# A change to a kernel

A Trainium2 kernel in Tile. Each change is traced through the code before it is run; then its result is given, and at the end why.

## The inputs

From the reference program:

~~~python
kernel_name = 'mk_cond_seq_d2_seqx_r2_6e005e'
~~~

The reference program's inputs, by name, type and shape:

~~~text
x: float32 [2, 2048, 512]
cond_1024: float32 [2, 512]
mask_BxSxSx11_ik0: int32 [2, 2048, 2048, 11]
L0_cond_Wq: float32 [512, 512]
L0_cond_bq: float32 [512]
L0_cond_Wk: float32 [512, 512]
L0_cond_bk: float32 [512]
L0_cond_Wv: float32 [512, 512]
L0_cond_bv: float32 [512]
L0_cond_Wo: float32 [512, 512]
L0_cond_bo: float32 [512]
L0_cond_Wln1: float32 [512, 1024]
L0_cond_bln1: float32 [1024]
L0_cond_Wln2: float32 [512, 1024]
L0_cond_bln2: float32 [1024]
L0_cond_W1: float32 [512, 2048]
L0_cond_b1: float32 [2048]
L0_cond_W2: float32 [2048, 512]
L0_cond_b2: float32 [512]
L1_cond_W_self: float32 [512, 1024]
L1_cond_b_self: float32 [512]
L1_cond_w_bias: float32 [11]
L1_cond_b_bias: float32 []
L1_cond_Wq: float32 [2, 512, 512]
L1_cond_bq: float32 [2, 512]
L1_cond_Wk: float32 [2, 512, 512]
L1_cond_bk: float32 [2, 512]
L1_cond_Wout: float32 [2, 16, 32, 512]
L1_cond_bout: float32 [2, 512]
~~~

## The kernel

This version passes the check below. Parts that the changes do not touch are left out, as marked.

~~~python
import math
from collections import deque
from contextlib import ExitStack, contextmanager
import concourse.bass as bass
import concourse.tile as tile
from concourse import mybir
from concourse.bass import ds, ts
from concourse.masks import make_identity
from concourse._compat import with_exitstack
F32 = mybir.dt.float32
F32R = mybir.dt.float32r
F16 = mybir.dt.float16
# ... lines 13 to 17 left out
PSUM = bass.MemoryType.PSUM
DRAM = bass.MemoryType.DRAM
P = 128
B, S, D = 2, 2048, 512
KC = D // P
H, HD = 16, 32
# ... lines 24 to 26 left out
NT = S // P
TB = 512
NTB = S // TB
# ... lines 30 to 33 left out
HM = H * M
NR = 4 * M
SCALE = 1.0 / math.sqrt(HD)
# ... lines 37 to 40 left out
EQ = 4
# ... lines 42 to 82 left out
        self.tile, self.writes, self.reads, self.all = tile, [], [], set()
        self.before = last.all if last is not None else ()
class Order:
# ... lines 86 to 91 left out
        self.tc, self.on, self.gate = tc, False, None
# ... lines 93 to 114 left out
        c, op.after = cost(engine, name, outs[0], ins, kw)
# ... lines 116 to 161 left out
    def flush(self):
# ... lines 163 to 187 left out
        while len(done) < len(self.ops):
            best = None
            for e, f in self.free.items():
# ... lines 191 to 194 left out
                if pend[e] and (not at or min(at) > pend[e][0][0]):
                    r = max(f, pend[e][0][0])
                    while pend[e] and pend[e][0][0] <= r + AHEAD:
                        r1, i, op = heapq.heappop(pend[e])
# ... lines 199 to 230 left out
        for op in done:
# ... lines 232 to 238 left out
            if op.behind is not None and op.engine == "POOL":
# ... lines 240 to 248 left out
def kind(engine, name, args, ins):
    if engine == "PE":
        wide = ins[0].dtype not in (F16, BF16)
        return F32 if wide else SHORT if math.prod(c for _, c in args[0].ap[1:]) < 128 else HALF
    if engine == "ACT" and name == "activation":
        f = args[2]
        return None if f in (AF.Identity, AF.Relu, AF.Square) else f
    return None
def shares_port(engine, name, out, ins, kw):
# ... lines 258 to 264 left out
    if name in ("tensor_copy", "tensor_scalar") and len(ours) == 1:
        return getattr(out.tensor, "space", None) != PSUM and kw.get("accum_out") is None
    return len(ours) > 1
def cost(engine, name, out, ins, kw):
# ... lines 269 to 274 left out
        after = total / row * (9 + row / 24.5) / 16
# ... lines 276 to 278 left out
    psum = any(getattr(a.tensor, "space", None) == PSUM for a in ins)
# ... lines 280 to 283 left out
    if engine == "ACT":
        return (52 if psum else 93) + 0.8325 * n + 93 * min(pointers, 1), 0.0
# ... lines 286 to 288 left out
    fast = name in ("tensor_copy", "tensor_scalar", "memset") and not psum
# ... lines 290 to 298 left out
class Slots:
    def __init__(self, order, pool, plan):
        self.order, self.pool, self.plan, self.turn = order, pool, plan, {}
    def __call__(self, tag, shape, dtype, name):
        ring = self.plan.get(tag, [tag])
        i = self.turn[tag] = self.turn.get(tag, -1) + 1
        slot = ring[i % len(ring)]
# ... lines 306 to 308 left out
def places():
    w = lambda *ranges: [f"w{i}" for a, b in ranges for i in range(a, b)]
    h = lambda *ranges: [f"h{i}" for a, b in ranges for i in range(a, b)]
    el = [f"el{i}" for i in range(4)]
    q = [f"q{i}" for i in range(3)]
    plan = {
# ... lines 315 to 318 left out
        "squares": ["l0"], "g_c": ["l1"], "g_b": ["l2"], "w2": ["vf0", "ab0", "el0", "el1"],
        "bnd": ["h9"], "mag": ["el3"], "part": ["eh2"], "mod_row": ["w9"],
        "va": w((2, 4), (0, 2)), "va_rest": ["l2", "l3"], "el": el,
        "ab": ["ab0", "ab1"], "sums": ["l0"], "os": ["l4", "l5"],
        "vs": w((4, 5)), "bv": ["vf1"], "bo": w((6, 7)), "qk2": w((15, 17)), "u2": ["h9"],
        "wg": w((5, 7)), "x": w((7, 9)), "uf": ["l1"], "ep": ["ep0", "ep1"],
        "m2": ["m2_0", "m2_1"], "m1": ["m1_0", "m1_1"], "tr": ["tr_0", "tr_1"],
        "m3": ["m3_0", "m3_1"], "mv": ["mv_0", "mv_1"], "rstd": ["rstd_0", "rstd_1"],
        "bn": ["bn_0", "bn_1"],
        "wo": [f"v{i}" for i in range(4)], "xr": ["vf0", "vf1"], "xr_a": ["vf0", "vf1"] + h((4, 6)), "ob": ["h8", "h9"],
# ... lines 329 to 334 stand in the diff
        "wbl": ["l0"], "ai": ["l1", "vf0", "vf1"], "af": ["l2"], "cv": ["l3"], "lab1": ["l4", "l5", "l6", "l7"],
        "cvt": ["v3"], "oo": ["v2"],
# ... lines 337 to 344 stand in the diff
@with_exitstack
def transformer_then_graph_attention(
    ctx, tc, x, condT, mask, Wq, bqC, Wk, bkC, Wv, bv, Wo, bo, Wln1, bln1C, Wln2, bln2C,
    W1, b1C, W2, b2, WselfN, WselfT, bselfC, brows, wbias, bbias, gWqT, gbqC, gWkT, gbkC,
    gWoutT, kmask, gmask, out,
):
    nc = tc.nc
    const = ctx.enter_context(tc.tile_pool(name="const", bufs=1))
    dram = ctx.enter_context(tc.tile_pool(name="dram", bufs=1, space=DRAM))
    sb_pool = ctx.enter_context(tc.tile_pool(name="slots", bufs=1))
    ps_pool = ctx.enter_context(tc.tile_pool(name="banks", bufs=1, space=PSUM))
    ident = const.tile([P, P], F32, name="ident", tag="ident")
    make_identity(nc, ident)
    order = Order(tc)
    T, V, A, G, Q = (Engine(order, n, e) for n, e in (
        ("PE", nc.tensor), ("DVE", nc.vector), ("ACT", nc.scalar), ("POOL", nc.gpsimd),
        ("SP", nc.sync)))
    sb = Slots(order, sb_pool, places())
    bank = Slots(order, ps_pool, {
        "up": ["s0", "s1", "s2", "av", "misc"], "late": ["av", "misc"], "st": ["s0", "s1", "s2"], "mx0": ["x0", "x1"],
        "mx1": ["x2"], "ph": ["x1", "x2", "av"], "gs": ["misc", "s0", "s1"], "gp": ["s2", "x0"],
        "pg": ["x1", "x2", "av"]})
    def fixed(shape, name, dtype=F32):
        return const.tile(shape, dtype, name=name, tag=name)
    def load(t, src):
        Q.dma_start(out=t, in_=src)
        return t
    def copy(eng, dst, src):
        if eng is A:
            A.copy(dst, src)
        elif eng is G:
            G.tensor_scalar(dst, src, 1.0, 0.0, ALU.mult, ALU.add)
        else:
            V.tensor_copy(dst, src)
    def split(hi, lo, src, eh, el):
        copy(eh, hi, src)
        el.tensor_tensor(lo, src, hi if hi.dtype == F16 else hi.bitcast(F32), ALU.subtract)
    def mm3(acc, lh, ll, rh, rl, start, stop):
        T.matmul(acc, lhsT=lh, rhs=rh, start=start, stop=False)
        T.matmul(acc, lhsT=lh, rhs=rl, start=False, stop=False)
        T.matmul(acc, lhsT=ll, rhs=rh, start=False, stop=stop)
    kpf = lambda w: w.rearrange("(k p) f -> p k f", p=P)
    eps = fixed([P, 1], "eps")
    G.memset(eps, EPS)
    mods = fixed([P, 2, 2 * KC, B], "mods")
    qb_c = fixed([P, B, KC, 2], "qb_c")
    gsum = fixed([P, B * NT], "gsum")
    qk_dram = [[dram.tile([2, D, S], F16, name=f"qk_{b}_{w}", tag=f"qk_{b}_{w}")
                for w in range(2)] for b in range(B)]
    ud_dram = [dram.tile([2, D, S // 2], F16, name=f"ud_{b}", tag=f"ud_{b}") for b in range(B)]
    h_dram = [[dram.tile([2, KC, P, TB], F32, name=f"h_{b}_{tb}", tag=f"h_{b}_{tb}")
               for tb in range(NTB)] for b in range(1)]
    v_dram = [dram.tile([S, H * VC], F16, name=f"v_{b}", tag=f"v_{b}") for b in range(B)]
    o_dram = [[dram.tile([S, P], F32, name=f"o_{b}_{g}", tag=f"o_{b}_{g}")
# ... lines 399 to 404 stand in the diff
    vmul_dram = dram.tile([1, D], F32, name="vmul_row", tag="vmul_row")
    cond_dram = dram.tile([B, D], F32, name="cond_row", tag="cond_row")
    row_dram = [dram.tile([P, 32], F16, name=f"row_{n}", tag=f"row_{n}") for n in range(4)]
    def load_x(b, tb, tag):
        return [load(sb(tag, [P, 2, D], F32, f"x_{b}_{tb}_{i}"),
                     x[b, tb * TB + i * TB // 2:tb * TB + (i + 1) * TB // 2, :]
                     .rearrange("(t p) f -> p t f", p=P)) for i in range(2)]
    order.on = True
    cond_t = load(fixed([P, KC, B], "cond_t"), condT)
    bln = [load(fixed([P, 2 * KC], f"bln{i}"), bc) for i, bc in enumerate((bln1C, bln2C))]
    bqk = fixed([P, 2, KC], "bqk")
    for i, src in enumerate((bqC, bkC)):
        load(bqk[:, i], src)
    x_first = [load_x(0, 0, "x_a")]
    w_ln = sb("raw", [P, KC, 2, D], F32, "w_ln")
    for k in range(KC):
        load(w_ln[:, k], Wln1[ts(k, P), :].rearrange("p (h f) -> p h f", h=2))
# ... lines 422 to 424 left out
    def load_qk(i, cols):
        for n, src in enumerate((Wq, Wk)):
            load(w_qk[i][:, n], kpf(src)[:, :, cols])
# ... lines 428 to 430 left out
    w_vr = load(sb("raw", [P, KC, D], F32, "w_v"), kpf(Wv))
    bv_b = load(sb("bv", [P, D], F32, "bv_b"), bv.partition_broadcast(P))
    x_first.append(load_x(0, 1, "x_a"))
    load_qk(1, slice(P, D))
    b1_c = load(fixed([P, NFC], "b1_c"), b1C)
    def modulation(i, oc, w, pm):
        for k in range(KC):
            T.matmul(pm[:, 0:B], lhsT=w(k), rhs=cond_t[:, k, :], start=(k == 0),
                     stop=(k == KC - 1))
        yield
        V.tensor_scalar(mods[:, i, oc, :], pm[:, 0:B], bln[i][:, oc:oc + 1],
# ... lines 442 to 454 left out
    for k in range(KC):
        for i in range(2):
            T.matmul(pr[i][0:B, :], lhsT=cond_t[:, k, :], rhs=w_ln[:, k, i, :], start=(k == 0),
                     stop=(k == KC - 1))
    mod_row = sb("mod_row", [B, 2, D], F32, "mod_row")
    A.copy(mod_row[:, 0], pr[0][0:B, :])
    V.tensor_copy(mod_row[:, 1], pr[1][0:B, :])
    pm = up()
    for oc in range(2 * KC):
        T.transpose(pm[:, oc * B:(oc + 1) * B], mod_row[:, oc // KC, ts(oc % KC, P)],
                    ident[0:B, 0:B])
    V.tensor_tensor(mods[:, 0], pm[:, 0:2 * KC * B].rearrange("p (o b) -> p o b", b=B),
                    bln[0].unsqueeze(2).to_broadcast([P, 2 * KC, B]), ALU.add)
    V.tensor_scalar(mods[:, 0, 0:KC], mods[:, 0, 0:KC], 1.0, None, ALU.add)
    squares = sb("squares", [P, 2 * KC * B], F32, "squares")
    V.tensor_tensor(squares, mods[:, 0].rearrange("p o b -> p (o b)"),
                    mods[:, 0].rearrange("p o b -> p (o b)"), ALU.mult)
# ... lines 472 to 479 left out
    def balance(g0, g1):
        bound = up()
        for g in range(g0, g1):
            w2 = sb("w2", [P, 2, KC, P], BF16, f"w2_{g}")
            A.activation(w2, raw_qk(g), AF.Square)
            for n in range(2):
                for k in range(KC):
                    T.matmul(bound[:, n * KC + g:n * KC + g + 1], lhsT=w2[:, n, k, :],
# ... lines 488 to 490 left out
        A.activation(bnd, bound[:, 0:2 * KC].rearrange("p (n g) -> p n g", n=2)[:, :, gs], AF.Sqrt,
                     scale=1024.0)
# ... lines 493 to 496 left out
        A.activation(mag[:, 1], mag[:, 0], AF.Sqrt)
# ... lines 498 to 503 left out
    def split_weights(n, g, tag):
        t = sb(tag, [P, 2, KC, P], F32R, f"w{n}_{g}")
        for i in range(2):
            k2 = slice(2 * i, 2 * i + 2)
            split(t[:, 0, k2], t[:, 1, k2], raw_qk(g)[:, n, k2], A, V if g == 0 and n else G)
        return t
    def store_weights(n, g, t):
        Q.dma_start(out=w_dram[n][g], in_=t.bitcast(F32).rearrange("p v k c -> p (v k c)"))
    w_first = [split_weights(n, 0, "wg_a") for n in range(2)]
    w_v, vmul = [], []
    def value_weights():
        bound = up()
        for i in range(2):
            w2 = sb("w2", [P, 2, D], BF16, f"w2_v{i}")
            A.activation(w2, w_vr[:, 2 * i:2 * i + 2], AF.Square)
            for k in range(2):
                T.matmul(bound, lhsT=g_b[:, 2 * i + k, :], rhs=w2[:, k, :], start=(i + k == 0),
                         stop=(i + k == 2))
        bnd = sb("bnd", [P, D], F32, "bnd")
        A.activation(bnd, bound, AF.Sqrt, scale=1024.0)
# ... lines 524 to 527 left out
        part = sb("part", [P, 2, D], I32, "part")
        V.tensor_scalar(part[:, 0], bnd.bitcast(I32), 0x7F800000, None, ALU.bitwise_and)
        V.tensor_scalar(part[:, 1], bnd.bitcast(I32), 0x7F800000, 0x7F800000, ALU.bitwise_xor,
                        ALU.bitwise_and)
        V.tensor_scalar(mag, part[:, 0].bitcast(F32), 2.0 ** -14, None, ALU.mult)
        Q.dma_start(out=vmul_dram, in_=mag[0:1])
        vmul.append(load(fixed([P, KC], "vmul"), vmul_dram.rearrange("o (g p) -> p (o g)", p=P)))
        V.tensor_scalar(bnd, part[:, 1].bitcast(F32), 2.0 ** 13, None, ALU.mult)
        V.tensor_tensor(bv_b, bv_b, bnd, ALU.mult)
        for v in range(2):
            w_v.append([sb("wv", [P, 2, D], F32R, f"wv_{v}_{i}") for i in range(2)])
        for k in range(KC):
            V.tensor_tensor(w_vr[:, k], w_vr[:, k], bnd, ALU.mult)
            split(w_v[0][k // 2][:, k % 2], w_v[1][k // 2][:, k % 2], w_vr[:, k], A, G)
# ... lines 542 to 548 left out
                yield
    def statistics(src, n, name, mv=None, rs=None):
        mv = sb("mv", [P, n, 2], F32, f"mv_{name}") if mv is None else mv
        rs = sb("rstd", [P, n], F32, f"rs_{name}") if rs is None else rs
        for i in range(n):
            st = sb("bn", [P, 6], F32, f"st_{name}_{i}")
            V.bn_stats(st, src(i))
            V.bn_aggr(mv[:, i, :], st)
            yield mv, rs
        A.activation(rs, mv[:, :, 1], AF.Sqrt, bias=eps)
# ... lines 559 to 565 stand in the diff
        else:
            mv, rs = stats
# ... lines 568 to 576 stand in the diff
            A.activation(pt, pt, AF.Identity, bias=mods[:, ln, KC + c, b:b + 1],
                         scale=mods[:, ln, c, b:b + 1])
            split(hi(c), lo(c), pt, A, V)
            yield HOLD if c == 0 else None
    whole, kept = [], {}
    def features(b, tb, p, name):
        if p:
            whole[:] = [sb(f"h{v}1", [P, KC, TB], F32R, f"h{v}_{b}_{tb}") for v in "hl"]
            return [[t[:, c] for c in range(KC)] for t in whole]
        return [[sb(f"h{v}{p}", [P, TB], F32R, f"h{v}_{b}_{tb}_{c}{name}") for c in range(KC)]
                for v in "hl"]
    def first_norm(b, tb, ps, xt, fast, to, stats=None):
        to[b, tb] = features(b, tb, tb % 2 if fast else 0, "")
        hi, lo = to[b, tb]
        yield from norm_block(ps, xt, 0, b, f"a{b}_{tb}", lambda c: hi[c], lambda c: lo[c],
                              stats)
        for v in range(2 if b == 0 else 0):
            if fast and tb % 2:
                Q.dma_start(out=h_dram[b][tb][v].rearrange("c p t -> p c t"), in_=whole[v].bitcast(F32))
            else:
                for c in range(KC):
                    Q.dma_start(out=h_dram[b][tb][v, c], in_=to[b, tb][v][c].bitcast(F32))
    def reload(b, tb, to, name):
        to[b, tb] = features(b, tb, 0, name)
        for c in range(KC):
            for v in range(2):
                Q.dma_start(out=to[b, tb][v][c].bitcast(F32), in_=h_dram[b][tb][v, c])
    def project(b, tb, ps, hi, lo, fast, groups=range(NG), values=True):
# ... lines 605 to 608 left out
        def product(operands):
# ... lines 610 to 612 left out
            pp = ps()
            for k in range(KC):
                lh, ll, rh, rl = operands(k)
                for v, (a, c) in enumerate(((lh, rh), (lh, rl), (ll, rh))):
                    T.matmul(pp, lhsT=a, rhs=c, start=(k == 0 and v == 0),
# ... lines 618 to 623 left out
        def scaled(w, g, pp):
            A.activation(pp, pp, AF.Identity, bias=bqk[:, w, g:g + 1], scale=qk_scale[:, w, g:g + 1])
        def finish_q(g, pp, dst):
            scaled(0, g, pp)
            o2 = sb("qk2", [P, 2, TB], F16, f"q2_{b}_{tb}_{g}")
            def one():
                split(o2[:, 0, :], o2[:, 1, :], pp, A, V)
                Q.dma_start(out=dst, in_=o2)
            side.append(one)
        def finish_k(g, pp, dst):
# ... lines 634 to 638 left out
            def one():
                A.copy(k1, first)
                split(o2[:, 0, :], o2[:, 1, :], pp, A, V)
                Q.dma_start(out=dst, in_=o2)
            def two():
                V.tensor_tensor(second, second, k1, ALU.subtract)
            def three():
                split(u2[:, 0], u2[:, 1], second, A, V)
                Q.dma_start(out=ud_dram[b][:, ts(g, P), ts(tb, TB // 2)]
                            .rearrange("v p t -> p v t"), in_=u2)
            side.extend((one, two, three))
        for g in groups:
            for w in range(2):
                if fast:
                    wg = w_first[w]
                else:
                    if len(groups) > 1 or (w, g) not in kept:
                        wg = kept[w, g] = sb("wg", [P, 2, KC, P], F32R, f"wg_{b}_{tb}_{g}_{w}")
                        Q.dma_start(out=wg.bitcast(F32).rearrange("p v k c -> p (v k c)"),
# ... lines 658 to 660 left out
                for pp in product(lambda k: (wgh[k], wgl[k], hi[k], lo[k])):
                    yield
                dst = qk_dram[b][w][:, ts(g, P), ts(tb, TB)].rearrange("v p t -> p v t")
                (finish_k if w else finish_q)(g, pp, dst)
                yield
        def finish_v(t, pp):
            vs = sb("vs_a" if fast else "vs", [P, H, VC], F16, f"vs_{b}_{tb}_{t}")
            v3 = pp.rearrange("p (h d) -> p h d", d=HD)
            def high():
                copy(A, vs[:, :, 1:1 + HD], v3)
                G.memset(vs[:, :, 0:1], 1.0)
            def low():
                V.tensor_tensor(vs[:, :, 1 + HD:VC], v3, vs[:, :, 1:1 + HD], ALU.subtract)
                Q.dma_start(out=v_dram[b][tb * TB + t * P:tb * TB + (t + 1) * P, :],
                            in_=vs.rearrange("p h c -> p (h c)"))
            side.extend((high, low))
        for t in range(4 if values else 0):
            for pp in product(lambda k: (hi[k][:, ts(t, P)], lo[k][:, ts(t, P)],
# ... lines 679 to 712 left out
    es, ehs, els, parts, ends = [], [], {}, {}, []
    def put(dst, src, low):
        for v, part in enumerate((0, 1, 0) if low == 1 else (0, 0, 1)):
# ... lines 716 to 740 left out
        T.matmul(mxs[m, c], lhsT=qst[n % 2][0:3 * HD, t // 8, t % 8 // 4, ts(t % 4, P)],
                 rhs=ust[0][:, n % 2, half] if c else kst[n % 3][0:3 * HD, half, :, 0:TB // 2],
                 start=True, stop=True)
# ... lines 744 to 752 left out
        V.tensor_tensor_reduce(out=sums, in0=mxs.pop((m, 0)), in1=mxs.pop(m), scale=1.0,
                               scalar=-3.4e38, op0=ALU.add, op1=ALU.max,
                               accum_out=m2s[n][:, t, half:half + 1])
# ... lines 756 to 760 left out
        A.activation(m3, m1, AF.Identity, bias=top_c, scale=-1.0 / ONE)
# ... lines 762 to 766 left out
        Q.dma_start(out=rd, in_=tr)
        Q.dma_start(out=qst[n % 2][3 * HD:KS, j].rearrange("v i t -> v (i t)")
                    .rearrange("v (j a c) -> v j a c", a=4, c=32),
                    in_=rd.rearrange("(a v j) c -> v j a c", a=4, v=4)[0:2])
# ... lines 771 to 773 left out
        T.matmul(sts[i], lhsT=kst[n % 3][:, kt // 8, kt % 8 // 4, ts(kt % 4, P)],
                 rhs=qst[n % 2][:, qb // 2, qb % 2], start=True, stop=True)
# ... lines 776 to 779 left out
    def exponents(i):
# ... lines 781 to 788 left out
        gates[u] = A.activation(es[u // EQ % 3][:, u % EQ, ts(i % 2, TB)], sts.pop(i), AF.Exp,
                                scale=SCALE)
# ... lines 791 to 795 left out
        G.dma_start(out=eh[:, 0:n], in_=e[:, 0:n])
    def low_parts(u):
# ... lines 798 to 801 left out
        el = els[u] = sb("el", [P, 2 * TB], F16, f"el_{u}")
# ... lines 803 to 805 left out
    def add(av, n, kt, hi, lo, start=False, stop=False):
# ... lines 807 to 829 left out
    def weigh(u):
# ... lines 831 to 837 left out
        eh, el = ehs[u // EQ % 3][:, u % EQ], els.pop(u)
# ... lines 839 to 847 left out
    def weighed(n, qb, av):
# ... lines 849 to 919 left out
    def output(ps, b, groups, bo_b, tail=""):
        ng = len(groups)
        def loaded(t):
            i, r = b * NTB + t // 4, ts(t % 4, P)
            ob = sb("ob" + tail, [P, ng, P], F32, f"ob_{b}_{groups[0]}_{t}")
            for k, g in enumerate(groups):
                Q.dma_start(out=ob[:, k, :], in_=o_dram[b][g][ts(t, P), :])
            xr = sb("xr" if b else "xr_a", [P, D], F32, f"xr_{b}_{groups[0]}_{t}")
            Q.dma_start(out=xr, in_=x[b, ts(t, P), :] if 0 in groups else x1_dram[i][r, :])
            return ob, xr
        new = loaded(0)
        yield
        for t in range(NT):
            i, r = b * NTB + t // 4, ts(t % 4, P)
            ob, xr = new
            pt = ps()
            for k in range(ng):
                T.transpose(pt[:, ts(k, P)], ob[:, k, :], ident)
            if 0 in groups:
                G.tensor_tensor(xr, xr, bo_b, ALU.add)
            pv = pt[:, 0:ng * P].rearrange("p (g t) -> p g t", g=ng)
            o2 = sb("oo2" + tail, [P, 2, ng, P], F32R, f"oo2_{b}_{groups[0]}_{t}")
            A.copy(o2[:, 0], pv)
            V.tensor_tensor(o2[:, 1], pv, o2[:, 0].bitcast(F32), ALU.subtract)
            if t + 1 < NT:
                new = loaded(t + 1)
            yield
            pp = ps()
# ... lines 948 to 953 left out
            Q.dma_start(out=x1_dram[i][r, :], in_=xr)
            yield
    def later_setup(ps):
        for oc in range(2 * KC):
            w = load(sb("ob", [P, KC, P], F32, f"wln2_{oc}"), kpf(Wln2)[:, :, ts(oc, P)])
            yield
            yield from modulation(1, oc, lambda k: w[:, k, :], ps())
        bself_c = load(fixed([P, KC], "bself_c"), bselfC)
        for b in range(B):
            G.tensor_copy(qb_c[:, b, :, 1], bself_c)
        for fc in range(KC):
            w = load(sb("ob", [P, KC, P], F32, f"wsq_{fc}"), kpf(WselfT[D:2 * D])[:, :, ts(fc, P)])
            yield
            pq = ps()
            for k in range(KC):
                T.matmul(pq[:, 0:B], lhsT=w[:, k, :], rhs=cond_t[:, k, :], start=(k == 0),
# ... lines 970 to 972 left out
        for b in range(B):
            pr = ps()
            for fc in range(KC):
                T.matmul(pr[0:2, ts(fc, P)], lhsT=qb_c[:, b, fc, :], rhs=ident, start=True,
# ... lines 977 to 979 left out
            Q.dma_start(out=cond_dram[b:b + 1], in_=row)
            yield
    gt_dram = [dram.tile([KC, P, D], F32, name=f"gt_{d}", tag=f"gt_{d}") for d in range(2)]
    gbq = fixed([P, 2, KC], "gbq")
    gy = fixed([P, 2, KC, B, 2], "gy")
    def folded_queries(ps):
        load(gbq, gbqC)
        ws = [load(sb("ws", [P, 2, D], F32, f"ws_{j}"),
                   WselfN[ts(j, 2 * P), :].rearrange("(c p) f -> p c f", p=P)) for j in range(2)]
        yield
        for d in range(2):
            for c in range(KC):
                w = load(sb("wq", [P, KC, P], F32, f"wq_{d}_{c}"), kpf(gWqT[d])[:, :, ts(c, P)])
                yield
                pk = ps()
                for fc in range(KC):
                    T.matmul(pk, lhsT=w[:, fc, :], rhs=ws[fc // 2][:, fc % 2], start=(fc == 0),
# ... lines 997 to 1001 left out
                Q.dma_start(out=gt_dram[d][c], in_=t)
                yield
                pk = ps()
                for fc in range(KC):
                    T.matmul(pk[:, 0:2 * B], lhsT=w[:, fc, :], rhs=qb_c[:, :, fc, :],
# ... lines 1007 to 1010 left out
                yield
    h2 = {}
    def second_norm(ps, i, xtag):
        xt = [load(sb(xtag, [P, 2, D], F32, f"x1_{i}_{j}"),
                   x1_dram[i][j * TB // 2:(j + 1) * TB // 2].rearrange("(t p) f -> p t f", p=P))
              for j in range(2)]
        yield
        hi, lo = h2[i] = [], []
        def new(to, name):
# ... lines 1020 to 1026 stand in the diff
        pair_scores(m, 1)
        pair_scores(m, 0)
        magnitude(m)
        largest(m)
    def early(n, j):
        for f in (load_differences, load_queries, load_keys):
            f(n, j)
    def beside(work, others, every):
        for i, _ in enumerate(work):
            if i % every == every - 1:
# ... lines 1037 to 1041 left out
    def norm(tb):
        xt = x_first[tb] if tb < 2 else load_x(0, tb, "x_a")
        return first_norm(0, tb, up, xt, True, h1)
    def some(tb, groups, values, ps=up):
        return project(0, tb, ps, *h1[0, tb], True, groups, values)
# ... lines 1047 to 1049 left out
    for _ in range(7):
# ... lines 1051 to 1062 left out
    for m in range(NT // 2):
# ... lines 1064 to 1069 left out
    for j in range(2):
        for m in range(NT // 2 if j == 0 else NT, NT + j * NT):
            first_largest(m)
        largest_rows(0, j)
    for i in range(3):
        es.append(sb(f"q{i}", [P, EQ, 2 * TB], F32, f"e_{i}"))
# ... lines 1076 to 1080 left out
    for i in range(3):
        ehs.append(sb(f"eh{i}", [P, EQ, 2 * TB], F16, f"eh_{i}"))
    for c in range(2):
        pair_scores(NU, 1 - c)
    def rest_of(b, groups):
        for tb in range(NTB):
            reload(b, tb, h1, f"_{groups[0]}")
            yield
            yield from project(b, tb, misc, *h1.pop((b, tb)), False, groups, False)
    mv1, rs1 = fixed([P, NT, 2], "mv_all"), fixed([P, NT], "rs_all")
    def second_statistics():
        for tb in range(NTB):
            xt = load_x(1, tb, "x")
            yield
            for i in range(4):
                st = sb("bn", [P, 6], F32, f"st_b_{tb}_{i}")
                V.bn_stats(st, xt[i // 2][:, i % 2, :])
                V.bn_aggr(mv1[:, tb * 4 + i, :], st)
                yield
    def second_batch():
        A.activation(rs1, mv1[:, :, 1], AF.Sqrt, bias=eps)
        V.reciprocal(rs1, rs1)
        for tb in range(NTB):
            xt = load_x(1, tb, "x")
            yield
            yield from first_norm(1, tb, misc, xt, False, h1,
                                  (mv1[:, tb * 4:tb * 4 + 4], rs1[:, tb * 4:tb * 4 + 4]))
            yield from project(1, tb, misc, *h1.pop((1, tb)), False)
    def to_half():
        yield from rest_of(0, (1,))
        others = second_statistics()
        for i, _ in enumerate(rest_of(0, (2, 3))):
# ... lines 1113 to 1115 left out
        for _ in others:
            pass
        yield from second_batch()
    def from_half():
        yield from later_setup(misc)
        yield from output_weights()
        bo_b = from_half.bo_b = load(sb("bo", [P, D], F32, "bo_b"), bo.partition_broadcast(P))
# ... lines 1123 to 1157 left out
                    t = sb("w16", [P, 2, 2, KC * 2 * P], F32R, f"w_{j}")
# ... lines 1159 to 1215 left out
    NCH = 2 * HM // P
# ... lines 1217 to 1223 left out
    def folded():
# ... lines 1225 to 1231 left out
        def spill(dst, shape, src, eh, el):
            n_f[0] += 1
            both = sb("fs", [shape[0], 2, *shape[1:]], F32R, f"fs_{n_f[0]}")
            for v in range(2):
                t = both[:, v]
                if v == 0:
                    hi = t
# ... lines 1239 to 1246 left out
        gate = fixed([P, B], "gate40")
        for b in range(B):
            V.tensor_scalar(gate[:, b:b + 1], gsum[:, b * NT:b * NT + 1], 0.0, None, ALU.not_equal)
            pt = misc()
            T.matmul(pt[0:1, 0:P], lhsT=gate[:, b:b + 1], rhs=ident, start=True, stop=True)
            V.tensor_copy(g40[0:1, b, :], pt[0:1, 0:M])
            x2t = fw(x2_dram[b * NTB][0:P, :])
            px = misc()
# ... lines 1255 to 1260 left out
        rows = [sb("fv", [2, D], F32, f"rows_{b}") for b in range(B)]
# ... lines 1262 to 1264 left out
        for fc in range(KC):
# ... lines 1266 to 1272 left out
            for b in range(B):
                T.matmul(pk[:, b * M:(b + 1) * M], lhsT=rows[b][:, ts(fc, P)],
# ... lines 1275 to 1277 left out
        for d in range(2):
            kbd = [sb("kbd", [P, B, 4, M], F32, f"kbd_{d}_{c}") for c in range(KC)]
            for c in range(KC):
                w = fw(kpf(gWkT[d])[:, :, ts(c, P)])
                pk = misc()
                for k in range(KC):
                    T.matmul(pk[:, 0:B * M], lhsT=w[:, k, :],
# ... lines 1285 to 1293 left out
            for k in range(KC):
                w = fw(gt_dram[d].rearrange("c p f -> p c f")[:, :, ts(k, P)])
                for half in range(2):
                    pk = misc()
                    for c in range(2):
                        T.matmul(pk[:, ts(c, B * NR)], lhsT=w[:, 2 * half + c, :],
# ... lines 1300 to 1302 left out
                    parts = [sb("fq", [P, B, 2, NR], F32R, f"fq_{n_f[0]}_{v}") for v in range(2)]
                    split(*parts, pk[:, 0:2 * B * NR].rearrange("p (c b x) -> p b c x", c=2, b=B),
                          A, V)
                    for b in range(B):
                        for v in range(2):
                            Q.dma_start(out=gq_dram[b][v][:, d * KC + k, ts(half, 2 * NR)]
                                        .rearrange("p (c x) -> p c x", c=2),
                                        in_=parts[v][:, b].bitcast(F32))
                    yield
            for b in range(B):
                pk = misc()
                for c in range(KC):
                    T.matmul(pk[0:2, ts(c, NR)], lhsT=gy[:, d, c, b, :],
# ... lines 1316 to 1319 left out
                Q.dma_start(out=uc_dram[b][:, d, :], in_=both)
                yield
            pk = misc()
            for k in range(KC):
                w = fv(gWoutT[d][ts(k, P), :])
                T.matmul(pk[0:B * M, :], lhsT=kv[:, k].rearrange("p b m -> p (b m)"), rhs=w,
                         start=(k == 0), stop=(k == KC - 1))
            both = sb("fs", [B * M, 2, D], F32R, f"gvf_{d}")
            split(both[:, 0], both[:, 1], pk[0:B * M, :], A, V)
            for b in range(B):
                for v in range(2):
                    Q.dma_start(out=gv_dram[b][v][:, d].rearrange("h m f -> m h f"),
# ... lines 1332 to 1335 left out
    def graph_weights():
        gm = load(fixed([P, NCH, HC], "gm"), gmask)
        for b in range(B):
            for c in range(NQ):
                if b == 0:
                    t = [weight([P, NB, HM], f"gq_{v}_{c}") for v in range(2)]
                elif c < 2:
                    if c == 0:
                        t4 = sb("w16", [P, 4, NB, HM], F32R, "gq_1")
# ... lines 1345 to 1348 left out
                for v in range(2):
                    u = slice(c * NB, min((c + 1) * NB, 2 * KC))
                    Q.dma_start(out=t[v][:, 0:u.stop - u.start].bitcast(F32),
                                      in_=gq_dram[b][v][:, u, :])
                    gq[b][v].append(t[v])
                yield
            if b == 0:
                for c in range(2):
                    for v in range(2):
                        t = weight([P, 2, D], f"wx_{v}_{c}")
                        Q.dma_start(out=t.bitcast(F32), in_=wx_dram[v][:, ts(c, 2), :])
                        wx.append(t)
                    yield
            if b == 0:
                t = [weight([P, NCH, HC, HD], f"gv_{v}") for v in range(2)]
            else:
                t = sb("w8", [P, 2, NCH, HC, HD], F32R, "gv_1")
                t = [t[:, v] for v in range(2)]
            for v in range(2):
                gc = load(sb("gc", [P, NCH, HD], F32, f"gc_{b}_{v}"),
                          gv_dram[b][v].rearrange("h d m f -> (h d m) f")
                          .rearrange("(c p) f -> p c f", p=P))
                V.tensor_tensor(t[v], gc.unsqueeze(2).to_broadcast([P, NCH, HC, HD]),
# ... lines 1372 to 1378 stand in the diff
    next(w_work)
    next(w_work)
    fold_work, graph_work = folded(), graph_weights()
    last_exp = gates[N - 1]
    g2_t = sb("g2", [P, 2, 2, TB], F32R, "g2")
    for i in range(B * NTB):
        hi, lo = h2.pop(i)
        nxt = second_norm(misc, i + 1, "x1") if i + 1 < B * NTB else None
        held = None
        gs = {}
        def mlp_out(fc):
            g2 = gs.pop(fc)
# ... lines 1391 to 1393 left out
        def residual(t):
            rt = load(sb("res", [P, D], F32, f"res_{i}_{t}"), x1_dram[i][ts(t, P), :])
            G.tensor_tensor(rt, rt, b2_b, ALU.add)
            return rt
        for fc in range(NFC):
# ... lines 1399 to 1402 left out
            for k in range(KC):
                mm3(ph, w1h[fc // 2][:, k, f], w1l[fc // 2][:, k, f], hi[k], lo[k],
                    k == 0, k == KC - 1)
            if fc == NFC - 1 and nxt is not None:
# ... lines 1407 to 1411 left out
            order.gate = last_exp
            last_gelu = A.activation(gf, ph, AF.Gelu, bias=b1_c[:, fc:fc + 1])
            order.gate = None
            g2 = gs[fc] = g2_t[:, fc % 2, 0], g2_t[:, fc % 2, 1]
            split(g2[0], g2[1], gf, V, V)
            if nxt is not None and held is None:
# ... lines 1418 to 1421 left out
            elif i <= NTB:
                for _ in range(2):
                    next(lab_work, None)
            elif i < B * NTB - 1:
                for _ in range(2):
                    next(fold_work, None)
            elif fc >= 4:
                next(graph_work, None)
        res = [residual(t) for t in range(4)]
        mlp_out(NFC - 2)
        mlp_out(NFC - 1)
        for t in range(4):
# ... lines 1434 to 1439 stand in the diff
                for _ in work:
                    pass
    def psum():
        n_up[0] += 1
        return bank("pg", [P, TB], F32, f"pg_{n_up[0]}")
# ... lines 1445 to 1453 stand in the diff
        Q.dma_start(out=rows[:, i], in_=brows[1 + i:2 + i].partition_broadcast(P))
    for i in range(2):
        G.tensor_add(r1, r1, rows[:, i])
    gate = fixed([P, B * NT], "gate")
# ... lines 1458 to 1481 stand in the diff
        b = i // NT
        w = sb("sc", [P, H, 2, M], F32, f"sc_{i}")
        for d in range(2):
            pa_ = bank("gs", [P, TB], F32, f"gs_{i}_{d}")
            for k in range(KC):
                u = d * KC + k
                mm3(pa_[:, 0:HM], xh[:, k, :], xl[:, k, :], gq[b][0][u // NB][:, u % NB, :],
                    gq[b][1][u // NB][:, u % NB, :], k == 0, k == KC - 1)
            V.tensor_tensor(w[:, :, d], pa_[:, 0:HM].rearrange("p (h m) -> p h m", m=M),
                            ct[:, d].rearrange("p (h m) -> p h m", m=M), ALU.add)
        G.tensor_tensor(w, w, oo[:, 0].unsqueeze(1).to_broadcast([P, H, 2, M]), ALU.mult)
        G.tensor_add(w, w, oo[:, 1].unsqueeze(1).to_broadcast([P, H, 2, M]))
# ... lines 1494 to 1496 left out
        G.tensor_sub(wf, wf, mx.unsqueeze(2).to_broadcast([P, 2 * H, M]))
        order.gate = last_gelu
        A.activation(wf, wf, AF.Exp)
        order.gate = None
# ... lines 1501 to 1504 left out
        return x2t, xh, xl, co, w
    def graph_outputs(i, x2t, xh, xl, co, w):
        b, t = i // NT, i % NT
        wth, wtl = wtt[i % 2 * 2], wtt[i % 2 * 2 + 1]
        wf = w.rearrange("p h d m -> p (h d m)")
        for c0, c1 in ((0, 3), (3, NCH)):
            pt = psum()
            for c in range(c0, c1):
                T.transpose(pt[:, ts(c - c0, P)], wf[:, ts(c, P)], ident)
            split(wth[:, c0:c1], wtl[:, c0:c1],
                  pt[:, 0:(c1 - c0) * P].rearrange("p (c t) -> p c t", t=P), A, V)
        pp = bank("gp", [P, TB], F32, f"gp_{i}")
        for k in range(KC):
            mm3(pp, xh[:, k, :], xl[:, k, :], wx[k // 2 * 2][:, k % 2, :],
                wx[k // 2 * 2 + 1][:, k % 2, :], k == 0, False)
        for c in range(NCH):
            f = slice(c * P // (2 * M) * HD, (c * P // (2 * M) + HC) * HD)
            mm3(pp[:, f], wth[:, c], wtl[:, c], *(gv[b][v][:, c].rearrange("p h f -> p (h f)")
                                                  for v in range(2)), False, c == NCH - 1)
        o = sb("o", [P, D], F32, f"o_{i}")
        V.tensor_tensor(co, pp, co, ALU.add)
# ... lines 1526 to 1538 stand in the diff
    import concourse.bacc as bacc
    from concourse.bass_utils import run_bass_kernel_spmd
    given = {k: np.asarray(v) for k, v in inputs.items()}
    f = lambda n: given["L0_cond_" + n]
    g = lambda n: given["L1_cond_" + n]
    cols = lambda a: np.ascontiguousarray(a.reshape(-1, P).T)
    f32 = np.float32
    kmask = np.zeros((P, 4), f32)
    row = np.arange(2 * HM).reshape(-1, P)
    gmask = (row[:, :, None] // (2 * M) == row[:, :1, None] // (2 * M) + np.arange(-(-P // (2 * M))))
    for h in range(4):
        kmask[h * HD:(h + 1) * HD, h] = 1
    args = {
# ... lines 1552 to 1557 left out
        "W1": f("W1"), "b1C": cols(f("b1")), "W2": f("W2"), "b2": f("b2"),
        "WselfN": g("W_self")[:, :D], "WselfT": g("W_self").T, "bselfC": cols(g("b_self")),
# ... lines 1560 to 1579 left out
~~~

## The check

Each version is built for the chip and then run in the instruction-level simulator with its race detector on. The run must end, and the outputs must be finite and agree with the reference within bounds. A version can fail by a data race, a semaphore race, a deadlock, NaN or inf, wrong values, a read of memory that it has not written, or a refusal by the build. The simulator fills memory that was never written with NaN and refuses most reads of bytes that still belong to an earlier tile. Tile gives a tile its slot at its first write; tiles of one tag take their slots in the order in which the code first writes them, while other ready work may be reordered; a deadlock over slots is found when the kernel is built. The race detector takes semaphore waits and drains, with what follows from them, as order. Queue order serves between TensorE's matmuls and transposes, except in the row-tile case below; on another engine it does not order a compute instruction's write after an earlier compute instruction's read, whatever the distance. It also counts as data races, when nothing orders them, two engines on one PSUM bank and 32-partition quadrant, reads included; two matmuls from different row tiles of one tiling mode into one bank and quadrant; and two Pool instructions in which different Q7 cores both read or both write the same 16 partitions, the cores being counted from each operand's start partition. A wait on an engine's compute instruction covers its earlier compute instructions. Most reads of SBUF or PSUM bytes last written under another tensor's name are refused, padding included.

## Change 1, to the kernel above

~~~diff
--- before.py
+++ after.py
@@ -329,6 +329,7 @@
         "oo2": w((15, 17)), "x1_a": w((7, 9)), "ob_b": ["l0"], "oo2_b": ["v2"],
         "w": w((4, 6), (7, 9), (2, 4), (14, 15), (11, 13), (9, 10), (15, 17), (10, 11), (13, 14),
                (0, 2)),
+        "turned": ["ep0", "ep1"], "x2h": w((6, 7)),
         "w8": ["eh0", "eh1"], "w16": q, "gh": h((0, 4), (8, 9)), "gl": h((4, 8), (9, 10)),
         "x1": ["v0", "v1"], "wr": ["ab0", "ab1"] + el[2:4], "gf": el[0:2],
         "g2": ["eh2"], "b2": w((6, 7)), "res": el[2:4] + ["ab0", "ab1"],
@@ -337,8 +338,8 @@
         "fw": ["vf0", "vf1"], "fv": ["ab0", "ab1"], "fs": ["v2"], "fq": ["l0", "l1", "l2", "l3"],
         "ws": w((4, 6)), "wq": h((0, 2)), "ft": h((2, 4)),
         "kbd": ["l4", "l5", "l6", "l7"], "gc": ["l4", "l5", "l6", "l7"], "kv": ["v3"], "kh": ["m1_0", "m1_1"],
-        "x2t": ["vf0", "vf1", "ab0", "ab1"], "oos": ["l0", "l1", "l2", "l3"], "sc": ["v0", "v1", "v2"],
-        "rw": ["v3"], "r1": ["h2"], "rows": ["v2"], "co": h((3, 4), (4, 8)),
+        "x2t": ["vf0", "vf1", "ab0", "ab1"] + el[0:2], "oos": ["l0", "l1", "l2", "l3"], "sc": [f"v{i}" for i in range(4)],
+        "rw": h((0, 2)), "r1": ["h2"], "rows": ["v2"], "co": h((3, 10)),
         "gmx": ["mv_0", "mv_1"], "gsm": ["tr_0", "tr_1"], "o": el[2:4],
     }
     return plan
@@ -399,6 +400,8 @@
                for g in range(NG)] for b in range(B)]
     x1_dram = [dram.tile([TB, D], F32, name=f"x1_{i}", tag=f"x1_{i}") for i in range(B * NTB)]
     x2_dram = [dram.tile([TB, D], F32, name=f"x2_{i}", tag=f"x2_{i}") for i in range(B * NTB)]
+    x2t_dram = [dram.tile([2, D, P], F32, name=f"x2t_{i}", tag=f"x2t_{i}") for i in range(B * NT)]
+    n2_dram = [dram.tile([D, TB], F32, name=f"n2_{i}", tag=f"n2_{i}") for i in range(B * NTB)]
     lab_dram = [dram.tile([P, 4 * M], F32, name=f"lab_{i}", tag=f"lab_{i}") for i in range(B * NT)]
     w_dram = [[dram.tile([P, 2 * KC * P], F32, name=f"w_{n}_{g}", tag=f"w_{n}_{g}")
                for g in range(NG)] for n in range(2)]
@@ -559,7 +562,21 @@
         V.reciprocal(rs, rs)
         yield mv, rs
     HOLD = "hold"
-    def norm_block(ps, xt, ln, b, name, hi, lo, stats=None):
+    n_turned = [0]
+    def turn(src, dst, parts=None):
+        n_turned[0] += 1
+        y = sb("turned", [P, D], F32, f"turned_{n_turned[0]}")
+        V.transpose(y, src)
+        to = [(y, dst)]
+        if parts is not None:
+            A.copy(parts.bitcast(F32R), y)
+            G.tensor_tensor(y.bitcast(F32R), y, parts, ALU.subtract)
+            to = [(parts, dst[0]), (y, dst[1])]
+        for src, dst in to:
+            for i in range(4):
+                Q.dma_start(out=dst[:, ts(i, 32)].rearrange("(j a) t -> a j t", a=32),
+                            in_=src[ts(i, 32)].rearrange("a (j t) -> a j t", t=32))
+    def norm_block(ps, xt, ln, b, name, hi, lo, stats=None, turned=None):
         if stats is None:
             for mv, rs in statistics(lambda t: xt[t // 2][:, t % 2, :], 4, name):
                 yield
@@ -568,9 +585,21 @@
         for t in range(4):
             r = xt[t // 2][:, t % 2, :]
             V.tensor_scalar(r, r, mv[:, t, 0:1], rs[:, t:t + 1], ALU.subtract, ALU.mult)
+            if turned is not None:
+                turn(r, turned[:, ts(t, P)])
             if t % 2:
                 yield
         for c in range(KC):
+            if turned is not None:
+                if c % 2 == 0:
+                    xn = load(sb("x1", [P, 2, TB], F32, f"xn_{name}_{c}"),
+                              turned[c * P:(c + 2) * P].rearrange("(c p) t -> p c t", p=P))
+                pt = xn[:, c % 2]
+                A.activation(pt, pt, AF.Identity, bias=mods[:, ln, KC + c, b:b + 1],
+                             scale=mods[:, ln, c, b:b + 1])
+                split(hi(c), lo(c), pt, A, V)
+                yield HOLD if c == 0 else None
+                continue
             pt = ps()
             for t in range(4):
                 T.transpose(pt[:, ts(t, P)], xt[t // 2][:, t % 2, ts(c, P)], ident)
@@ -1020,7 +1049,7 @@
             to.append(sb(name, [P, TB], F32R, f"{name}_{i}_{len(to)}"))
             return to[-1]
         yield from norm_block(ps, xt, 1, i // NTB, f"m{i}", lambda c: new(hi, "gh"),
-                              lambda c: new(lo, "gl"))
+                              lambda c: new(lo, "gl"), None, n2_dram[i] if xtag == "x1" else None)
     h1 = {}
     first = [(t, a) for t0 in (0, NT // 2) for a in range(2) for t in range(t0, t0 + NT // 2)]
     def first_largest(m):
@@ -1372,7 +1401,8 @@
                                 gm.unsqueeze(3).to_broadcast([P, NCH, HC, HD]), ALU.mult)
                 gv[b].append(t[v])
             yield
-    b2_b = load(sb("b2", [P, D], F32, "b2_b"), b2.partition_broadcast(P))
+    b2_t = sb("b2", [P, 2, D], F32, "b2_t")
+    b2_b = load(b2_t[:, 0], b2.partition_broadcast(P))
     out_work = output(misc, 1, (NG - 1,), None, "_b")
     lab_work = labels()
     w_work = mlp_weights()
@@ -1434,6 +1464,7 @@
             V.scalar_tensor_tensor(res[t], po[t], 0.0, res[t], ALU.add, ALU.add,
                                    accum_out=gsum[:, i * 4 + t:i * 4 + t + 1])
             Q.dma_start(out=x2_dram[i][ts(t, P), :], in_=res[t])
+            turn(res[t], x2t_dram[i * 4 + t], b2_t[:, 1])
         for j, work in ((0, out_work), (NTB, lab_work), (B * NTB - 2, fold_work),
                         (B * NTB - 1, graph_work)):
             if i == j:
@@ -1445,9 +1476,8 @@
     uc = [[load(sb("w", [P, 2 * HM], F32, f"uc_{b}_{r}"),
                 uc_dram[b][r:r + 1].rearrange("o d m -> o (d m)").partition_broadcast(P))
            for r in range(2)] for b in range(B)]
-    rw = sb("rw", [P, B, D], F32, "rw")
-    for b in range(B):
-        Q.dma_start(out=rw[:, b], in_=cond_dram[b:b + 1].partition_broadcast(P))
+    rw = [load(sb("rw", [P, D], F32, f"rw_{b}"), cond_dram[b:b + 1].partition_broadcast(P))
+          for b in range(B)]
     r1 = load(sb("r1", [P, D], F32, "r1"), brows[0:1].partition_broadcast(P))
     rows = sb("rows", [P, 2, D], F32, "rows")
     for i in range(2):
@@ -1458,24 +1488,25 @@
     V.tensor_scalar(gate, gsum, 0.0, None, ALU.not_equal)
     consts = sb("g2", [P, 3, 2, HM], F32, "consts")
     t = sb("w16", [P, 4, 2, KC, P], F32R, "x2h")
-    x2h = [t[:, j] for j in range(4)]
-    t = sb("w16", [P, 4, NCH, P], F32R, "wtt")
-    wtt = [t[:, j] for j in range(4)]
+    x2h = [t[:, j] for j in range(4)] + [sb("x2h", [P, 2, KC, P], F32R, "x2h_4")]
+    t = sb("w16", [P, 4 * NCH * P + 2 * KC * P], F32R, "wtt")
+    wtt = [t[:, j * NCH * P:(j + 1) * NCH * P].rearrange("p (c t) -> p c t", t=P) for j in range(4)]
+    x2h.append(t[:, 4 * NCH * P:].rearrange("p (v c t) -> p v c t", v=2, t=P))
+    X2 = len(x2h)
     def graph_load(i):
         b, t = i // NT, i % NT
         x2t = load(sb("x2t", [P, D], F32, f"x2_{i}"), x2_dram[i // 4][ts(i % 4, P), :])
         oo = sb("oos", [P, 2, 2, M], F32, f"oo2_{i}")
         Q.dma_start(out=oo.rearrange("p o d m -> p (o d m)"), in_=lab_dram[i])
-        px = psum()
-        for c in range(KC):
-            T.transpose(px[:, ts(c, P)], x2t[:, ts(c, P)], ident)
-        xh, xl = x2h[i % 4][:, 0], x2h[i % 4][:, 1]
-        split(xh, xl, px.rearrange("p (c t) -> p c t", c=KC), A, V)
+        xh, xl = (x2h[i % X2][:, v] for v in range(2))
+        for v, part in enumerate((xh, xl)):
+            Q.dma_start(out=part.bitcast(F32),
+                        in_=x2t_dram[i][v].rearrange("(c p) t -> p c t", p=P))
         ct = consts[:, i % 3]
         V.scalar_tensor_tensor(ct.rearrange("p d m -> p (d m)"), uc[b][0], gate[:, i:i + 1],
                                uc[b][1], ALU.mult, ALU.add)
         co = sb("co", [P, D], F32, f"co_{i}")
-        A.activation(co, rw[:, b], AF.Identity, scale=gate[:, i:i + 1])
+        A.activation(co, rw[b], AF.Identity, scale=gate[:, i:i + 1])
         G.tensor_add(co, co, r1)
         return x2t, oo, ct, co, xh, xl
     def graph_scores(i, x2t, oo, ct, co, xh, xl):
@@ -1526,13 +1557,13 @@
         V.scalar_tensor_tensor(o, co, 0.0, x2t, ALU.max, ALU.add)
         Q.dma_start(out=out[b, ts(t, P), :], in_=o)
     loaded, weighed = {}, {}
-    for i in range(B * NT + 3):
+    for i in range(B * NT + 4):
         if i < B * NT:
             loaded[i] = graph_load(i)
         if 1 <= i <= B * NT:
             weighed[i - 1] = graph_scores(i - 1, *loaded.pop(i - 1))
-        if i >= 3:
-            graph_outputs(i - 3, *weighed.pop(i - 3))
+        if i >= 4:
+            graph_outputs(i - 4, *weighed.pop(i - 4))
     order.flush()
 def kernel(**inputs):
     import numpy as np
~~~

### Trace

1. The hunks, in order.
 - Plan: new tags `turned` (ep0, ep1) and `x2h` (w6).
 - Plan: `x2t` 4→6 slots (adds el0, el1), `sc` 3→4 (v0..v3), `rw` v3→h0,h1, `co` 5→7 (h3..h9).
 - DRAM: `x2t_dram` 32×[2,512,128] and `n2_dram` 8×[512,512].
 - `turn`: VectorE block transpose into `y`, optional high/low split, 4 or 8 stores.
 - `norm_block`: with `turned`, a DRAM round trip replaces the TensorE transposes and the PSUM tile.
 - `second_norm`: passes `n2_dram[i]` for xtag `x1` only.
 - `b2_t` is [P,2,D]; half 0 is the bias, half 1 scratch.
 - MLP tail: `turn(res[t], x2t_dram[...], b2_t[:, 1])`.
 - Graph part: `rw` becomes two tiles, `x2h` gets six places, `wtt` is carved from a flat tile, `px` goes, and outputs run four trips behind.

2. Index map of `turn`. The Trainium skill (VectorE, transpose paths) says that the Vector transpose works on independent 32×32 blocks. So y[32i+a, 32j+t] = src[32i+t, 32j+a]. The store takes partitions 32i.. of `y` as (a, j, t) into `dst[:, ts(i, 32)]` viewed as row 32j+a, column t. That gives dst[32j+a, 32i+t] = src[32i+t, 32j+a], i.e. dst[f, token]. For i=0 and i=3 alike, j runs 0..15, so all 512 rows and, over i, all 128 columns are written. The SBUF side keeps partition as dim 0, and the repartitioning is on the DRAM side, as the DMA page requires. Each run is 128 bytes: slow, but legal.

3. Can `for src, dst in to` spoil its own list by rebinding the names? `to` is built before the loop with `dst[0]` and `dst[1]` already evaluated. Both are [512,128], so the loop is sound.

4. Split in `turn`. ScalarE writes `parts` rounded, GpSimd writes `y = y - parts` in place, then `parts` goes to half 0 and `y` to half 1. The subtraction overwrites `y`, which ScalarE reads: write after read across engines, ordered by the tile's tracked accesses. In place it uses identical elements, each core staying on its own 16 partitions, so no cross-core read arises. Both operands are SBUF, legal for GpSimd. High plus low equals the original, as in `split`.

5. Is `parts` safe as a single scratch? For t=0 it is read by GpSimd and four stores; for t=1 ScalarE rewrites it. Same tile, so the rewrite waits for those readers. `b2_b` is half 0, and its readers `G.tensor_tensor(rt, rt, b2_b, ...)` touch other bytes. The tile is 2·512·4 = 4096 B in w6; `wg` [P,2,KC,P] fp32r in that ring is also 4096 B. No growth.

6. `turned` slots. `y` needs 2048 B in ep0/ep1. The `ep` tiles belong to the attention; their shape is in left-out lines, so no space sum can be formed. The first `turn` is in `second_norm(..., "x1")`, driven in the MLP loop. Successive `y` tiles alternate, and the third waits for the first's stores. None of those stores needs a later `y`, so no cycle.

7. `norm_block` on v0, v1. `xt` takes v0 and v1, then `xn` for c=0 takes v0 and for c=2 takes v1. Could the load into v0 wait on something behind it? It waits for the last readers of xt[0], namely `V.transpose(y, src)` for t=0,1, and for the stores into `n2_dram`, all earlier in code. For c=2, v1 waits on the transposes of t=2,3. Every norm takes four tiles, so the next begins at v0 again, whose last reader is `split(hi(1), ...)`. That precedes the next norm even across the `HOLD` yield. Closed.

8. Who writes the bytes `xn` reads? c=0 reads rows 0..255 and all 512 columns; t=0..3 write column ranges 0..127 through 384..511, all rows each. All four `turn` calls come before the `for c` loop. The view `(c p) t -> p c t` puts feature (c,p) on partition p, as the removed transposes did. DMA queue order would not give read after write, per the DMA page; the dependence is on a DRAM tile of Tile, as with `x2_dram`, so a semaphore wait is made. ACTIVATE and `split` then work on SBUF with all starts at partition 0: no quadrant mismatch.

9. `second_norm` for block 0 with `x1_a` passes None and keeps the old path. Blocks 1..7 use xtag "x1". A call in left-out lines would also follow this test, so both forms are covered.

10. Graph places. At trip T, load(T), scores(T-1), outputs(T-4).
 - `x2h`: at T=6 slot 0 is rewritten; block 0 was last read by outputs at T=4. Safe with 6.
 - `sc`: scores(T-1) reuses the slot of T-5, whose outputs ran at trip T-1. At T=5, sc_4 takes v0 after outputs(0) at T=4. Exactly 4 suffice.
 - `x2t`: load(6) reuses x2_0, read last at T=4. `co`: 7 slots, same reading. `oos` and `consts` (i%3) are consumed one trip later, unchanged.
 - Last trips: T=32 has scores(31), and T=32..35 have outputs 28..31. Bound B*NT+4 = 36 is right.

11. `wtt` carving. Matrix j occupies j·NCH·128 up to (j+1)·NCH·128, and the sixth `x2h` takes the trailing 1024 floats as (2,4,128). M's value is left out. `consts` [P,3,2,HM] sits in eh2, whose attention tile is 8192 B; M=20 gives 7680 B and NCH=5. Then `wtt` is (2560+1024)·4 = 14336 B within q's 16384 B. Even NCH=6 would give exactly 16384 B. The regions are disjoint. Its first writer is outputs(0) at T=4 or the load of block 5; `x2h` is first written at T=0.

12. Operands of the matmuls. `xh[:, k, :]` now comes from `x2t_dram[i][0]` as [feature, token], [P,KC,P], equal in layout to the removed `px` view. Writer: `turn(res[t], x2t_dram[i * 4 + t], ...)` for i=0..7, t=0..3, hence all 32 tiles, after the `accum_out` instruction has finished `res[t]`. The load bitcasts to fp32, as `gq` loads do. Removing `px` takes its evacuation with it; the remaining `pg` tiles have their own reads.

13. Moved slots. `rw` takes h0,h1 (2048 B each), last held by `gh` features of the MLP; `co` in h8,h9 follows `gh`/`gl`. `r1` stays in h2, outside both rings. sc_2 in v2 follows `rows`, read by `G.tensor_add(r1, r1, rows[:, i])` in code before trip 0. sc_3 in v3 follows `kv`. x2h_4 in w6 follows `b2_t`, last used at i=7; ring `w` skips w6. x2t in el0,el1 follows `gf`. Each wait points to earlier code.

14. Weighing. The riskiest new access is the SBUF reload from `n2_dram` into v0 while its source tile lives there. It closes because all `turn` calls precede `xn = load(...)` and read only earlier data. Next is `sc` with exactly four slots, closed by outputs(T-5) at trip T-1. What remains open is the unseen size of `ep`, and how the left-out engine wrapper prices a Vector `transpose`. Nothing printed yields a fault; the forecast is a pass.

Verdict before the run: it passes the check (chance of passing: 80 in 100).

### Result

The version passed the check. It also gave the right result on a Trainium2 chip.

## Why change 1 passed

A near version deadlocked:

~~~text
DeadlockException: Deadlock detected!
Tile x2_7_9962 (needed by I-48193, InstDMACopy from kernel.py::234) is waiting for a slot of tag 'vf1' of pool 'slots' (bufs=1); all of that tag's slots are held by x2_1_9902.
Tile x2h_6_9897 (needed by I-47569, InstDMACopy from kernel.py::234) is waiting for a slot of tag 'w1' of pool 'slots' (bufs=1); all of that tag's slots are held by uc_1_1_9887.
Tile x2h_5_9896 (needed by I-47572, InstDMACopy from kernel.py::234) is waiting for a slot of tag 'w0' of pool 'slots' (bufs=1); all of that tag's slots are held by uc_1_0_9886.
[cut]
~~~

From that version to this one:

~~~diff
--- before.py
+++ after.py
@@ -330,5 +330,5 @@
         "w": w((4, 6), (7, 9), (2, 4), (14, 15), (11, 13), (9, 10), (15, 17), (10, 11), (13, 14),
                (0, 2)),
-        "turned": ["ep0", "ep1"], "x2h": w((6, 7), (0, 2)),
+        "turned": ["ep0", "ep1"], "x2h": w((6, 7)),
         "w8": ["eh0", "eh1"], "w16": q, "gh": h((0, 4), (8, 9)), "gl": h((4, 8), (9, 10)),
         "x1": ["v0", "v1"], "wr": ["ab0", "ab1"] + el[2:4], "gf": el[0:2],
@@ -1489,9 +1489,9 @@
     consts = sb("g2", [P, 3, 2, HM], F32, "consts")
     t = sb("w16", [P, 4, 2, KC, P], F32R, "x2h")
-    x2h = [t[:, j] for j in range(4)] + [sb("x2h", [P, 2, KC, P], F32R, f"x2h_{j}")
-                                         for j in range(4, 7)]
+    x2h = [t[:, j] for j in range(4)] + [sb("x2h", [P, 2, KC, P], F32R, "x2h_4")]
+    t = sb("w16", [P, 4 * NCH * P + 2 * KC * P], F32R, "wtt")
+    wtt = [t[:, j * NCH * P:(j + 1) * NCH * P].rearrange("p (c t) -> p c t", t=P) for j in range(4)]
+    x2h.append(t[:, 4 * NCH * P:].rearrange("p (v c t) -> p v c t", v=2, t=P))
     X2 = len(x2h)
-    t = sb("w16", [P, 4, NCH, P], F32R, "wtt")
-    wtt = [t[:, j] for j in range(4)]
     def graph_load(i):
         b, t = i // NT, i % NT
~~~

The tightest place is where the six rotating `x2h` operands live. `graph_load` reads `uc[b][0]` and `uc[b][1]` at every trip, so for b=1 both stay live through load 31. The near version's message shows `uc_1_0` in w0 and `uc_1_1` in w1. Its plan `w((6, 7), (0, 2))` put `x2h_5` and `x2h_6` on those same slots. They are first written by loads 5 and 6, while the holders are released only after later loads that still read them, so neither side can move. The message names both pairs. The `x2_7` wait on vf1, held by `x2_1`, is likely a consequence of that stall.

The passing version keeps one `x2h` slot, w6, which the `w` ring skips and `b2_t` has finished with. It carves the sixth place from `t[:, 4 * NCH * P:]` of the `wtt` tile, whose slot is in ring q. That adds no tile and no wait on `uc`. Six places are enough: slot 0 is rewritten at trip 6, after outputs(0) at trip 4.

The deciding rule, from the message: a tile with bufs=1 waits until the slot's holder is released.

The trace in hindsight. The forecast was right. Step 13 decided it, with "ring `w` skips w6", and steps 10 and 11 gave the six places and the disjoint tail. Step 13 did not name `uc` as the long-lived holder of w0 and w1, the hazard that the near version met. Step 11 took M=20 as a guess, and step 6 left the size of `ep` open. Step 9 rested on left-out lines for block 0. The pass settles that the build accepts the slots and the wrapped `transpose`, both left open in step 14; the separate chip run gave the right result.

To carry over. When a rotating buffer gets extra slots from a shared ring, list which tiles hold those slots and until which trip they are read. A tile read at every later trip cannot give its slot to one first written in an earlier trip, where those reads come behind work that needs the new tile.
